# A change to a kernel

A Trainium2 kernel in Tile for eight cores. Each change is traced through the code before it is run; then its result is given, and at the end why.

## The inputs

From the reference program:

~~~python
kernel_name = 'mk_macaron_d1_jaxref_r4_d1dc18'
~~~

The reference program's inputs, by name, type and shape, before any split over the cores:

~~~text
L0_attn_x: bfloat16 [16, 512, 256]
L0_attn_Wq: bfloat16 [256, 256]
L0_attn_bq: bfloat16 [256]
L0_attn_Wk: bfloat16 [256, 256]
L0_attn_bk: bfloat16 [256]
L0_attn_Wv: bfloat16 [256, 256]
L0_attn_bv: bfloat16 [256]
L0_attn_Wo: bfloat16 [256, 256]
L0_attn_bo: bfloat16 [256]
L0_ffn_sim_matrix: bfloat16 [256, 16]
L0_ffn_gates: bfloat16 [16]
L0_ffn_q_proj: bfloat16 [16, 256, 64]
L0_ffn_k_proj: bfloat16 [16, 256, 64]
L0_ffn_v_proj: bfloat16 [16, 256, 64]
L0_ffn_o_proj: bfloat16 [16, 64, 256]
~~~

## The kernel

This version passes the check below. Parts that the changes do not touch are left out, as marked.

~~~python
import math
import concourse.bass as bass
import concourse.tile as tile
from concourse import mybir
from concourse.masks import make_identity, make_causal_mask
F32 = mybir.dt.float32
BF = mybir.dt.bfloat16
I16 = mybir.dt.int16
U16 = mybir.dt.uint16
ACT = mybir.ActivationFunctionType
ALU = mybir.AluOpType
AX = mybir.AxisListType
NCORES = 8
NB = 2
L = 512
C = 256
NE = 16
HD = 64
NH = 16
TOPK = 31
LN2 = math.log(2.0)
SC = 7168.0
BIG = 128.0
LO, HI = 10240.0, 12032.0
MAGIC = 12582912.0
TG = TOPK - 0.5
K1 = SC / ((HI - LO) * 62.0)
K2 = SC / 180.0
def input_shard_spec():
    return {"L0_attn_x": (("core_a", "core_b", "hbm"), None, None)}
def bc(ap, shape):
    return ap.to_broadcast(shape)
def kernel(tc, ins, outs):
    nc = tc.nc
    out = outs[0]
    from contextlib import ExitStack
    with ExitStack() as es:
        es.enter_context(nc.allow_low_precision(reason="bf16 operands"))
        es.enter_context(nc.allow_non_contiguous_dma(reason="small weight loads"))
        K(tc, ins, out, es).run()
class K:
    def __init__(self, tc, ins, out, es):
        self.tc, self.nc, self.ins, self.out = tc, tc.nc, ins, out
        self.const = es.enter_context(tc.tile_pool(name="const", bufs=1))
        self.big = es.enter_context(tc.tile_pool(name="bigsb", bufs=1))
        self.wk = es.enter_context(tc.tile_pool(name="wk", bufs=1))
        self.sm = es.enter_context(tc.tile_pool(name="sm", bufs=2))
        self.ab = es.enter_context(tc.tile_pool(name="ab", bufs=2))
        self.pe = es.enter_context(tc.tile_pool(name="pe", bufs=2, space=bass.MemoryType.PSUM))
        self.pd = es.enter_context(tc.tile_pool(name="pd", bufs=2, space=bass.MemoryType.PSUM))
        self.pm = es.enter_context(tc.tile_pool(name="pmm", bufs=2, space=bass.MemoryType.PSUM))
        self.pf = es.enter_context(tc.tile_pool(name="pf", bufs=2, space=bass.MemoryType.PSUM))
    def pse(self, shape=(128, 512), dt=F32):
        return self.pe.tile(list(shape), dt, tag="pe", name="pe")
    def psd(self, shape=(128, 512), dt=F32):
        return self.pd.tile(list(shape), dt, tag="pd", name="pd")
    def psm(self, shape=(128, 512), dt=F32):
        return self.pm.tile(list(shape), dt, tag="pm", name="pm")
    def psf(self, tag):
        return self.pf.tile([128, 512], F32, tag=tag, name=tag)
    def setup(self):
        nc, ins, const = self.nc, self.ins, self.const
# ... lines 63 to 65 left out
        self.xin = self.ab.tile([128, 8, C], BF, name="xin", tag="MN")
        sim = const.tile([128, 2, NE], BF, name="sim")
        gt = const.tile([1, NE], BF, name="gt")
        self.wqk = const.tile([128, 2, NE, 128], BF, name="wqk")
        self.wv = const.tile([128, 2, NE, HD], BF, name="wv")
        self.wo_e = const.tile([128, 8, C], BF, name="wo_e")
# ... lines 72 to 80 left out
        self.ident = const.tile([128, 128], BF, name="ident")
# ... lines 82 to 85 left out
        self.causal = const.tile([128, 128], BF, name="causal")
        make_causal_mask(nc, self.causal[:], -30000.0)
        wnat = self.ab.tile([128, 4, 2, C], BF, name="wnat", tag="MN")
        bqb = const.tile([128, 4], BF, name="bqb")
        nc.vector.memset(bqb[:], 0.0)
        bvc = const.tile([128, 2], BF, name="bvc")
        bo = const.tile([1, C], BF, name="bo")
# ... lines 93 to 101 left out
        self.X = [self.big.tile([128, 4, C], F32, name=f"X{b}") for b in range(NB)]
        for b in range(NB):
            (nc.vector if b == 0 else nc.gpsimd).tensor_copy(out=self.X[b][:], in_=self.xin[:, b * 4:b * 4 + 4, :])
        self.epsb = const.tile([128, 1], F32, name="epsb")
        nc.vector.memset(self.epsb[:], 1e-5)
        self.nbias = const.tile([128, 1], F32, name="nbias")
        nc.vector.memset(self.nbias[:], 20.0 * LN2)
        self.nbias2 = const.tile([128, 1], F32, name="nbias2")
        nc.vector.memset(self.nbias2[:], 20.0 * LN2 - math.log(16.0))
        self.tiny = const.tile([128, 1], F32, name="tiny")
        nc.vector.memset(self.tiny[:], 1e-18)
        self.flag = const.tile([128, 16], F32, name="flag")
        nc.vector.memset(self.flag[:], 0.0)
        self.dmax = const.tile([128, 16], F32, name="dmax")
        nc.vector.memset(self.dmax[:], 0.0)
        self.iota8 = const.tile([128, 8], F32, name="iota8")
        for i in range(8):
            nc.vector.memset(self.iota8[:, i:i + 1], float(i))
        self.bd = const.tile([128, 128], BF, name="bd")
# ... lines 121 to 123 left out
        self.hm = const.tile([128, 4, 128], BF, name="hm")
# ... lines 125 to 127 left out
        ones = const.tile([128, 128], BF, name="ones")
        nc.vector.memset(ones[:], 1.0)
        self.ones = ones
        self.sel = const.tile([16, 16, 128], BF, name="sel")
        nc.vector.tensor_copy(out=self.sel[:], in_=self.ident[0:16, 0:16].unsqueeze(2).to_broadcast([16, 16, 128]))
        simf = const.tile([128, 2, NE], F32, name="simf")
        nc.vector.tensor_copy(out=simf[:], in_=sim[:])
        simsqf = const.tile([128, 2, NE], F32, name="simsqf")
        nc.vector.tensor_mul(out=simsqf[:], in0=simf[:], in1=simf[:])
        onesf = const.tile([128, 128], F32, name="onesf")
        nc.vector.memset(onesf[:], 1.0)
        ps = self.psm()
        for ct in range(2):
            nc.tensor.matmul(ps[:, 0:NE], onesf[:], simsqf[:, ct, :], start=(ct == 0), stop=(ct == 1))
        ss = const.tile([128, NE], F32, name="ss")
# ... lines 143 to 145 left out
        self.simn = const.tile([128, 2, NE], BF, name="simn")
        nc.vector.tensor_mul(out=self.simn[:], in0=simf[:], in1=ss[:].unsqueeze(1).to_broadcast([128, 2, NE]))
        ps = self.psm()
        nc.tensor.matmul(ps[:, 0:NE], ones[0:1, :], gt[:], start=True, stop=True)
        self.sig = const.tile([128, NE], F32, name="sig")
# ... lines 151 to 154 left out
    def setup_attn(self):
        nc, const = self.nc, self.const
        wnat, bqb, bvc, bo = self.raw
        self.wqT = const.tile([128, 2, 4, 4, 32], BF, name="wqT")
        self.wkT = const.tile([128, 2, 4, 4, 32], BF, name="wkT")
        nc.vector.memset(self.wqT[:], 0.0)
        nc.vector.memset(self.wkT[:], 0.0)
        self.wvT = const.tile([128, 2, C], BF, name="wvT")
        self.woT = const.tile([128, 2, C], BF, name="woT")
# ... lines 164 to 176 left out
        self.bq4 = const.tile([128, 4], F32, name="bq4")
        nc.vector.tensor_scalar_mul(out=self.bq4[:], in0=bqb[:], scalar1=0.25)
        ps = self.psm()
        for ct in range(2):
            nc.tensor.matmul(ps[0:1, 0:C], bvc[:, ct:ct + 1], self.woT[:, ct, :], start=(ct == 0), stop=(ct == 1))
        self.brow = const.tile([1, C], BF, name="brow")
        nc.vector.tensor_add(out=self.brow[:], in0=ps[0:1, 0:C], in1=bo[:])
    def layernorm_T(self, b, want_rn):
        nc = self.nc
        X = self.X[b]
        st = self.sm.tile([128, 4, 6], F32, tag="st", name="st")
        mv = self.sm.tile([128, 4, 2], F32, tag="mv", name="mv")
# ... lines 189 to 191 left out
        lnv = self.sm.tile([128, 4], F32, tag="lnv", name="lnv")
        rstd = self.sm.tile([128, 4], F32, tag="rstd", name="rstd")
# ... lines 194 to 196 left out
        if want_rn:
            u = self.sm.tile([128, 4], F32, tag="u", name="u")
            rn = self.sm.tile([128, 4], F32, tag="rn", name="rn")
# ... lines 200 to 204 left out
        xn = self.wk.tile([128, 4, C], BF, tag="xn", name="xn", bufs=1)
# ... lines 206 to 208 left out
        ps = self.psm((128, 2, L), BF)
# ... lines 210 to 212 left out
        hT = self.wk.tile([128, 2, L], BF, tag="hT", name="hT", bufs=2)
        nc.vector.tensor_copy(out=hT[:], in_=ps[:])
        return hT, rn
    def ffn(self, b, acc=None):
        nc = self.nc
        hT, rn = self.layernorm_T(b, True)
        ps = self.psm()
# ... lines 220 to 224 left out
        def gtile(nm, dt=F32):
            return self.sm.tile(S4, dt, tag=nm, name=nm, bufs=2)
# ... lines 227 to 230 left out
        m8 = self.sm.tile([128, 4, 8], F32, tag="m8", name="m8")
        for t in range(4):
            nc.vector.max(out=m8[:, t, :], in_=lg[:, t, :])
        gm = self.sm.tile([128, 4], F32, tag="gm", name="gm")
        nc.vector.tensor_scalar_max(out=gm[:], in0=m8[:, :, 0], scalar1=0.0)
        inact = self.sm.tile([128, 4], F32, tag="inact", name="inact")
# ... lines 237 to 240 left out
        M = gtile("M")
# ... lines 242 to 247 left out
        sm_ = self.sm.tile([128, 4], F32, tag="sm_", name="sm_")
# ... lines 249 to 255 left out
        rwT = self.wk.tile([16, L], BF, tag="rwT", name="rwT")
        nc.vector.tensor_copy(out=rwT[:], in_=pst[:])
        psqk, psv = [(acc or self.psm)() for _ in range(2)]
        G = {}
        def scale(e):
            rwb = self.wk.tile([128, L], BF, tag="rwb", name="rwb", bufs=2)
            psr = self.pse()
            nc.tensor.matmul(psr[:], self.sel[:, e, :], rwT[:], start=True, stop=True)
            nc.scalar.copy(out=rwb[:], in_=psr[:])
            G[e] = self.wk.tile([128, 2, L], BF, tag="G", name="G", bufs=2)
            nc.vector.tensor_mul(out=G[e][:], in0=hT[:], in1=rwb[:].unsqueeze(1).to_broadcast([128, 2, L]))
        scale(0)
        scale(1)
        for e in range(NE):
            if e + 2 < NE:
                scale(e + 2)
            for ct in range(2):
                first, last = (e == 0 and ct == 0), (e == 15 and ct == 1)
                nc.tensor.matmul(psqk[:], self.wqk[:, ct, e, :], G[e][:, ct, :], start=first, stop=last)
                for t in range(4):
                    nc.tensor.matmul(psv[:, t * HD:(t + 1) * HD], G[e][:, ct, t * 128:(t + 1) * 128], self.wv[:, ct, e, :],
                                     start=(first and t == 0), stop=last, skip_group_check=True)
            if e % 2:
                yield
        qk = self.wk.tile([128, L], BF, tag="qk", name="qk")
        nc.scalar.copy(out=qk[:], in_=psqk[:])
        v2 = self.wk.tile([128, 4, 2, HD], BF, tag="v2", name="v2")
        nc.vector.tensor_copy(out=v2[:], in_=psv[:, 0:256].rearrange("p (t d) -> p t d", d=HD).unsqueeze(2).to_broadcast([128, 4, 2, HD]))
        psk = self.psm()
        nc.tensor.matmul(psk[0:64, :], self.ident[64:128, 64:128], qk[64:128, :], start=True, stop=True)
        kT = self.wk.tile([64, L], BF, tag="kT", name="kT")
        nc.scalar.mul(out=kT[:], in_=psk[0:64, :], mul=0.125)
        PT = self.ab.tile([128, 4, L], BF, tag="D", name="PT", bufs=16)
        for qt in range(4):
            n = (qt + 1) * 128
            pss = self.pse()
            nc.tensor.matmul(pss[:, 0:n], qk[0:64, qt * 128:(qt + 1) * 128], kT[:, 0:n], start=True, stop=False)
            nc.tensor.matmul(pss[:, n - 128:n], self.ident[:], self.causal[:], start=False, stop=True)
            nm = self.sm.tile([128, 1], F32, tag="nm", name="nm")
            nc.vector.tensor_reduce(out=nm[:], in_=pss[:, 0:n], axis=AX.X, op=ALU.max, negate=True)
            P = self.wk.tile([128, L], BF, tag="P", name="P", bufs=2)
            rs = self.sm.tile([128, 1], F32, tag="rs", name="rs")
            nc.scalar.activation(out=P[:, 0:n], in_=pss[:, 0:n], func=ACT.Exp, bias=nm[:], accum_out=rs[:])
            nc.vector.reciprocal(out=rs[:], in_=rs[:])
            nc.vector.tensor_scalar_mul(out=P[:, 0:n], in0=P[:, 0:n], scalar1=rs[:])
            pt = self.psm((128, 4, 128), BF)
            for kt in range(qt + 1):
                nc.tensor.transpose(pt[:, kt, :], P[:, kt * 128:(kt + 1) * 128], self.ident[:])
            nc.vector.tensor_copy(out=PT[:, 0:qt + 1, qt * 128:(qt + 1) * 128], in_=pt[:, 0:qt + 1, :])
            yield
        psa = self.psm()
        for kt in range(4):
            nc.tensor.matmul(psa[:, kt * 128:L], v2[:, kt, :, :].rearrange("p a b -> p (a b)"), PT[:, kt, kt * 128:L],
                             start=(kt == 0), stop=(kt == 3))
        aT = self.wk.tile([128, L], BF, tag="aT", name="aT")
        nc.scalar.copy(out=aT[:], in_=psa[:])
        pso = [(acc or self.psm)() for _ in range(2)]
        mx = {}
        def mix(kt):
            psr = self.pse()
            nc.tensor.matmul(psr[:], self.sel[:].rearrange("p e n -> p (e n)")[:, kt * 256 + 64:kt * 256 + 192], rwT[:], start=True, stop=True)
            rwb2 = self.wk.tile([128, L], BF, tag="rwb", name="rwb2", bufs=2)
            nc.scalar.copy(out=rwb2[:], in_=psr[:])
            mx[kt] = self.wk.tile([128, L], BF, tag="mx", name="mx", bufs=2)
            nc.vector.tensor_mul(out=mx[kt][:], in0=aT[:], in1=rwb2[:])
        mix(0)
        mix(1)
        for kt in range(8):
# ... lines 324 to 333 left out
    def attn_begin(self, b):
        nc = self.nc
        hT, _ = self.layernorm_T(b, False)
        VA = self.wk.tile([128, 4, NH, 17], BF, tag="VA", name="VA", bufs=2)
# ... lines 338 to 346 left out
        hs = self.sm.tile([128, 2], F32, tag="hs", name="hs")
        nc.vector.reduce_sum(out=hs[:], in_=hT[:], axis=AX.X)
        nc.vector.tensor_scalar_mul(out=hs[:], in0=hs[:], scalar1=1.0 / L)
        hC = self.wk.tile([128, 2, L], BF, tag="hC", name="hC", bufs=1)
        for ct in range(2):
            nc.vector.tensor_scalar(out=hC[:, ct, :], in0=hT[:, ct, :], scalar1=hs[:, ct:ct + 1], scalar2=None, op0=ALU.subtract)
        return dict(b=b, hT=hT, hC=hC, VA=VA, P=[])
    def project(self, B):
        nc, wk, hT, hC = self.nc, self.wk, B["hT"], B["hC"]
        QT, KT, cbd = [], [], []
        for g in range(4):
            QT.append(wk.tile([128, L], BF, tag="QT", name="QT", bufs=8))
            KT.append(wk.tile([128, L], BF, tag="KT", name="KT", bufs=8))
            psq = self.psm()
            for ct in range(2):
                nc.tensor.matmul(psq[:], self.wqT[:, ct, g, :, :].rearrange("p a b -> p (a b)"), hT[:, ct, :], start=(ct == 0), stop=(ct == 1))
            nc.scalar.activation(out=QT[g][:], in_=psq[:], func=ACT.Identity, scale=0.25, bias=self.bq4[:, g:g + 1])
            psk = self.psm()
            for ct in range(2):
                nc.tensor.matmul(psk[:], self.wkT[:, ct, g, :, :].rearrange("p a b -> p (a b)"), hC[:, ct, :], start=(ct == 0), stop=(ct == 1))
            nc.vector.tensor_copy(out=KT[g][:], in_=psk[:])
            if g % 2:
                yield
        Kn = self.ab.tile([128, 4, L], BF, tag="D", name="Kn", bufs=16)
        for t in range(4):
            psn = self.psm()
            for ct in range(2):
                nc.tensor.matmul(psn[:], hC[:, ct, t * 128:(t + 1) * 128], self.wkT[:, ct, :, :, :].rearrange("p g a b -> p (g a b)"),
                                 start=(ct == 0), stop=(ct == 1))
            if t % 2:
                nc.scalar.copy(out=Kn[:, t, :], in_=psn[:])
            else:
                nc.vector.tensor_copy(out=Kn[:, t, :], in_=psn[:])
        yield
        for g in range(4):
            psc = self.psm()
            for t in range(4):
                nc.tensor.matmul(psc[:, 0:128], Kn[:, t, g * 128:(g + 1) * 128], Kn[:, t, g * 128:(g + 1) * 128], start=(t == 0), stop=(t == 3))
            cbd.append(wk.tile([128, 128], BF, tag="cbd", name="cbd", bufs=4))
            nc.vector.scalar_tensor_tensor(out=cbd[g][:], in0=psc[:, 0:128], scalar=1.0 / L, in1=self.bd[:], op0=ALU.mult, op1=ALU.mult)
        yield
        for g in range(4):
            psy = self.psm()
            nc.tensor.matmul(psy[:], cbd[g][:], QT[g][:], start=True, stop=True)
            Z = wk.tile([128, L], BF, tag="pj", name="Z", bufs=3)
            nc.vector.tensor_mul(out=Z[:], in0=psy[:], in1=QT[g][:])
            psz = self.psm()
            nc.tensor.matmul(psz[:], self.bd[:], Z[:], start=True, stop=True)
            rs = wk.tile([128, L], BF, tag="pj", name="rsd", bufs=3)
            nc.scalar.activation(out=rs[:], in_=psz[:], func=ACT.Ln, bias=self.tiny[:])
            rsb = wk.tile([128, L], BF, tag="pj", name="rsb", bufs=3)
            nc.scalar.activation(out=rsb[:], in_=rs[:], func=ACT.Exp, scale=-0.5)
            QN = wk.tile([128, L], BF, tag="QN", name="QN", bufs=6)
            nc.vector.tensor_mul(out=QN[:], in0=QT[g][:], in1=rsb[:])
            B["P"].append(dict(QT=QT[g], QN=QN, KT=KT[g]))
            yield
    def per_head(self, Q, qt, tag, bufs):
        t = self.wk.tile([128, 4, 128], BF, tag=tag, name=tag, bufs=bufs)
        self.nc.gpsimd.tensor_tensor(out=t[:], in0=Q[:, qt * 128:(qt + 1) * 128].unsqueeze(1).to_broadcast([128, 4, 128]),
                                     in1=self.hm[:], op=ALU.mult)
        return t
    def s16(self, nm, bufs=2):
        return self.sm.tile([128, 16], F32, tag=nm, name=nm, bufs=bufs)
    def fold(self, fo, base, w, M, first, last):
        n = L // w
        for c in range(n):
            self.nc.tensor.matmul(fo[:, base:base + 4 * w].rearrange("p (t k) -> p t k", t=4), self.ident[:],
                                  M[:, :, c * w:(c + 1) * w], start=(first and c == 0), stop=(last and c == n - 1), skip_group_check=True)
    def gen_score(self, st):
        nc, ts, tt, stt = self.nc, self.ts, self.tt, self.stt
        D = [self.ab.tile([128, 4, L], I16, tag="D", name="D", bufs=16) for _ in range(4)]
        st["D"] = D
        fo = self.psf("fo")
        qt, P = st["qt"], st["B"]["P"]
        for hg in range(4):
            while len(P) <= hg:
                yield
            KT = P[hg]["KT"]
            Qh = self.per_head(P[hg]["QN"], qt, "QNh", 3)
            for j in range(4):
                ps = self.psd()
                nc.tensor.matmul(ps[:], Qh[:, j, :], KT[:], start=True, stop=True)
                nc.scalar.activation(out=D[hg][:, j, :], in_=ps[:], func=ACT.Copy, scale=SC)
            yield
            M = self.ab.tile([128, 4, L], BF, tag="M", name="M", bufs=2)
            ts(out=M[:], in0=D[hg][:], scalar1=LO, scalar2=HI, op0=ALU.max, op1=ALU.min)
            self.fold(fo, hg * 128, 32, M, hg == 0, hg == 3)
            yield
        ta = self.s16("ta")
        nc.vector.reduce_sum(out=ta[:], in_=fo[:].rearrange("p (t k) -> p t k", t=16), axis=AX.X)
        ts(out=ta[:], in0=ta[:], scalar1=K1, scalar2=float(round((LO + HI) / 2 - K1 * (L * LO + TG * (HI - LO))) + MAGIC), op0=ALU.mult, op1=ALU.add)
        ts(out=ta[:], in0=ta[:], scalar1=-MAGIC, scalar2=None, op0=ALU.add)
        st["ta"] = ta
    def narrow(self, st):
        nc, ts, tt, stt = self.nc, self.ts, self.tt, self.stt
        D, ta = st["D"], st["ta"]
        fo = self.psf("fo")
        for j in range(4):
            M = self.ab.tile([128, 4, L], BF, tag="M", name="M", bufs=2)
            for i in range(4):
                k = j * 4 + i
                ts(out=M[:, i, :], in0=D[j][:, i, :], scalar1=ta[:, k:k + 1], scalar2=None, op0=ALU.is_ge)
            self.fold(fo, j * 128, 32, M, j == 0, j == 3)
            if j % 2:
                yield
        ca = self.s16("ca")
        nc.vector.reduce_sum(out=ca[:], in_=fo[:].rearrange("p (t k) -> p t k", t=16), axis=AX.X)
        nb = self.s16("nb")
        stt(out=nb[:], in0=ca[:], scalar=K2, in1=ta[:], op0=ALU.mult, op1=ALU.add)
        ts(out=nb[:], in0=nb[:], scalar1=-1.0, scalar2=float(round(TG * K2) + MAGIC), op0=ALU.mult, op1=ALU.add)
        ts(out=nb[:], in0=nb[:], scalar1=-MAGIC, scalar2=0.5, op0=ALU.add, op1=ALU.add)
        st["nb"] = nb
    def select(self, st):
        nc, ts, tt, stt = self.nc, self.ts, self.tt, self.stt
        D, nb = st["D"], st["nb"]
        acc, dv, sg, of, ix = [self.s16(n) for n in ("acc", "dv", "sg", "of", "ix")]
        m8 = self.sm.tile([128, 16, 8], F32, tag="m8s", name="m8s")
        for k in range(16):
            jk = self.wk.tile([128, L], BF, tag="jk", name="jk", bufs=1)
            nc.scalar.activation(out=jk[:], in_=D[k // 4][:, k % 4, :], func=ACT.Sign, bias=nb[:, k:k + 1], accum_out=acc[:, k:k + 1])
            if k % 8 == 7:
                yield
        for hf in range(2):
            a, d, g, o, x, n = [t[:, 8 * hf:8 * hf + 8] for t in (acc, dv, sg, of, ix, nb)]
            ts(out=g, in0=a, scalar1=2 * TG - L, scalar2=-2.0, op0=ALU.is_ge, op1=ALU.mult)
            ts(out=d, in0=a, scalar1=0.5, scalar2=L / 2 - TG, op0=ALU.mult, op1=ALU.add)
            ts(out=g, in0=g, scalar1=1.0, scalar2=None, op0=ALU.add)
            stt(out=x, in0=d, scalar=-1.0, in1=d, op0=ALU.mult, op1=ALU.max)
            tt(out=o, in0=g, in1=n, op=ALU.mult)
            ts(out=o, in0=o, scalar1=-0.5, scalar2=None, op0=ALU.add)
            for k2 in range(4 * hf, 4 * hf + 4):
                y = self.ab.tile([128, 2, L], I16, tag="y", name="y", bufs=2)
                for i in range(2):
                    k = 2 * k2 + i
                    nc.gpsimd.tensor_scalar(out=y[:, i, :], in0=D[k // 4][:, k % 4, :], scalar1=sg[:, k:k + 1], scalar2=of[:, k:k + 1], op0=ALU.mult, op1=ALU.add)
                    nc.vector.max(out=m8[:, k, :], in_=y[:, i, :].bitcast(U16))
                if k2 % 2:
                    yield
        oh = self.sm.tile([128, 16, 8], F32, tag="oh", name="oh")
        stt(out=oh[:], in0=ix[:].unsqueeze(2).to_broadcast([128, 16, 8]), scalar=-0.5,
            in1=self.iota8[:].unsqueeze(1).to_broadcast([128, 16, 8]), op0=ALU.add, op1=ALU.is_equal)
        tt(out=oh[:], in0=oh[:], in1=m8[:], op=ALU.mult)
        T = self.s16("T")
        nc.vector.reduce_sum(out=T[:], in_=oh[:], axis=AX.X)
        nb = self.s16("nb")
        ts(out=T[:], in0=T[:], scalar1=-65536.0, scalar2=None, op0=ALU.add)
        stt(out=nb[:], in0=of[:], scalar=-1.0, in1=of[:], op0=ALU.mult, op1=ALU.min)
        tt(out=self.flag[:], in0=self.flag[:], in1=T[:], op=ALU.min)
        tt(out=self.flag[:], in0=self.flag[:], in1=nb[:], op=ALU.min)
        tt(out=T[:], in0=T[:], in1=of[:], op=ALU.subtract)
        tt(out=T[:], in0=T[:], in1=sg[:], op=ALU.mult)
        st["T"] = T
    def gen_attend(self, st):
        nc, ts, tt, stt = self.nc, self.ts, self.tt, self.stt
        b, qt, D, T, P, VA = st["B"]["b"], st["qt"], st["D"], st["T"], st["B"]["P"], st["B"]["VA"]
        ctx = self.wk.tile([128, C], BF, tag="ctx", name="ctx", bufs=2)
        for hg in range(4):
            KT = P[hg]["KT"]
            Qh = self.per_head(P[hg]["QT"], qt, "QTh", 2)
            MN = self.ab.tile([128, 4, L], BF, tag="MN", name="MN", bufs=2)
            for j in range(4):
                k = hg * 4 + j
                ts(out=MN[:, j, :], in0=D[hg][:, j, :], scalar1=T[:, k:k + 1], scalar2=-BIG, op0=ALU.is_lt, op1=ALU.mult)
            ET = self.ab.tile([128, 4, L], BF, tag="ET", name="ET", bufs=2)
            for kt in range(4):
                ps = self.pse()
                nc.tensor.matmul(ps[:], KT[:, kt * 128:(kt + 1) * 128], Qh[:].rearrange("p a b -> p (a b)"), start=True, stop=True)
                for j in range(4):
                    nc.tensor.matmul(ps[:, j * 128:(j + 1) * 128], MN[:, j, kt * 128:(kt + 1) * 128], self.ident[:], start=False, stop=True,
                                     skip_group_check=True)
                nc.scalar.activation(out=ET[:, kt, :], in_=ps[:], func=ACT.Exp)
                if kt % 2:
                    yield
            av = self.psm()
            for j in range(4):
                for kt in range(4):
                    nc.tensor.matmul(av[:, j * 17:j * 17 + 17], ET[:, kt, j * 128:(j + 1) * 128], VA[:, kt, hg * 4 + j, :],
                                     start=(kt == 0), stop=(kt == 3))
            avv = av[:, 0:68].rearrange("p (h d) -> p h d", h=4)
            dm = self.dmax[:, hg * 4:hg * 4 + 4]
            tt(out=dm, in0=avv[:, :, 16], in1=dm, op=ALU.max)
            rc = self.sm.tile([128, 4], F32, tag="rc4", name="rc4")
            nc.vector.reciprocal(out=rc[:], in_=avv[:, :, 16])
            nc.vector.tensor_mul(out=ctx[:, hg * 64:hg * 64 + 64].rearrange("p (h d) -> p h d", h=4), in0=avv[:, :, 0:16],
                                 in1=rc[:].unsqueeze(2).to_broadcast([128, 4, 16]))
        yield
        ps = self.psm((128, 2, 128), BF)
        for ct in range(2):
            nc.tensor.transpose(ps[:, ct, :], ctx[:, ct * 128:(ct + 1) * 128], self.ident[:])
        cT = self.wk.tile([128, 2, 128], BF, tag="cTt", name="cTt", bufs=2)
        nc.scalar.copy(out=cT[:], in_=ps[:])
        pso = self.psm((128, C))
        for ct in range(2):
            nc.tensor.matmul(pso[:], cT[:, ct, :], self.woT[:, ct, :], start=(ct == 0), stop=False)
        nc.tensor.matmul(pso[:], self.ones[0:1, :], self.brow[:], start=False, stop=True)
        xs = self.X[b][:, qt, :]
        nc.vector.tensor_add(out=xs, in0=pso[:], in1=xs)
    def ffn_tile(self, b, t, kv, mine):
        nc = self.nc
        X = self.X[b][:, t, :]
        sm, wk = self.sm, self.wk
        def small(nm, n, dt=F32):
            return sm.tile([128, n], dt, tag=nm + "t", name=nm + "t", bufs=2)
        st, mv, lnv, rstd, u, rn = small("st", 6), small("mv", 2), small("lnv", 1), small("rstd", 1), small("u", 1), small("rn", 1)
        nc.vector.bn_stats(out=st[:], in_=X)
        nc.vector.bn_aggr(out=mv[:], in_=st[:])
        nc.scalar.activation(out=lnv[:], in_=mv[:, 1:2], func=ACT.Ln, bias=self.epsb[:])
        nc.scalar.activation(out=rstd[:], in_=lnv[:], func=ACT.Exp, scale=-0.5)
        xn = wk.tile([128, C], BF, tag="xnt", name="xnt")
        nc.vector.tensor_scalar(out=xn[:], in0=X, scalar1=mv[:, 0:1], scalar2=rstd[:], op0=ALU.subtract, op1=ALU.mult)
        nc.vector.tensor_mul(out=u[:], in0=rstd[:], in1=rstd[:])
        nc.vector.tensor_mul(out=u[:], in0=u[:], in1=mv[:, 1:2])
        nc.vector.tensor_scalar_max(out=u[:], in0=u[:], scalar1=1e-24 / 256.0)
        nc.scalar.activation(out=u[:], in_=u[:], func=ACT.Ln, scale=float(2.0 ** 40))
        nc.scalar.activation(out=rn[:], in_=u[:], func=ACT.Exp, scale=-0.5, bias=self.nbias2[:])
        ps = self.psm((128, 2, 128), BF)
        for ct in range(2):
            nc.tensor.transpose(ps[:, ct, :], xn[:, ct * 128:(ct + 1) * 128], self.ident[:])
        hT = wk.tile([128, 2, 128], BF, tag="hTt", name="hTt")
        nc.vector.tensor_copy(out=hT[:], in_=ps[:])
        yield
        ps = self.psm()
        for ct in range(2):
            nc.tensor.matmul(ps[:, 0:NE], hT[:, ct, :], self.simn[:, ct, :], start=(ct == 0), stop=(ct == 1))
        lg, fb, M, ex = small("lg", NE), small("fb", NE), small("M", NE), small("ex", NE)
        m8, gm, inact, s_ = small("m8", 8), small("gm", 1), small("inact", 1), small("s_", 1)
        nc.vector.scalar_tensor_tensor(out=lg[:], in0=ps[:, 0:NE], scalar=rn[:], in1=self.sig[:], op0=ALU.mult, op1=ALU.subtract)
        nc.vector.max(out=m8[:], in_=lg[:])
        nc.vector.tensor_scalar_max(out=gm[:], in0=m8[:, 0:1], scalar1=0.0)
        nc.vector.tensor_single_scalar(out=inact[:], in_=m8[:, 0:1], scalar=0.0, op=ALU.is_le)
        nc.vector.tensor_scalar(out=fb[:], in0=lg[:], scalar1=m8[:, 1:2], scalar2=inact[:], op0=ALU.is_ge, op1=ALU.mult)
        nc.vector.scalar_tensor_tensor(out=M[:], in0=lg[:], scalar=0.0, in1=fb[:], op0=ALU.is_gt, op1=ALU.max)
        nc.vector.tensor_scalar(out=ex[:], in0=lg[:], scalar1=0.0, scalar2=gm[:], op0=ALU.max, op1=ALU.subtract)
        nc.scalar.activation(out=ex[:], in_=ex[:], func=ACT.Exp)
        nc.vector.tensor_mul(out=ex[:], in0=ex[:], in1=M[:])
        nc.vector.reduce_sum(out=s_[:], in_=ex[:], axis=AX.X)
        nc.vector.reciprocal(out=s_[:], in_=s_[:])
        rw = small("rw", NE, BF)
        nc.vector.tensor_scalar_mul(out=rw[:], in0=ex[:], scalar1=s_[:])
        pst = self.psm((16, 128), BF)
        nc.tensor.transpose(pst[:], rw[:], self.ident[:])
        rwT = wk.tile([16, 128], BF, tag="rwTt", name="rwTt")
        nc.vector.tensor_copy(out=rwT[:], in_=pst[:])
        yield
        pq = self.psm()
        G = {}
        def scale(c):
            psr = self.pse((128, 4, 128))
            for i in range(4):
                nc.tensor.matmul(psr[:, i, :], self.sel[:, 4 * c + i, :], rwT[:], start=True, stop=True)
            rwb = wk.tile([128, 4, 128], BF, tag="rwb", name="rwbt", bufs=2)
            nc.scalar.copy(out=rwb[:], in_=psr[:])
            G[c] = wk.tile([128, 2, 4, 128], BF, tag="G", name="Gt", bufs=2)
            nc.vector.tensor_mul(out=G[c][:], in0=hT[:].unsqueeze(2).to_broadcast([128, 2, 4, 128]),
                                 in1=rwb[:].unsqueeze(1).to_broadcast([128, 2, 4, 128]))
        scale(0)
        scale(1)
        for c in range(4):
            if c + 2 < 4:
                scale(c + 2)
            for i in range(4):
                for ct in range(2):
                    e = 4 * c + i
                    first, last = (e == 0 and ct == 0), (e == 15 and ct == 1)
                    nc.tensor.matmul(pq[:, 0:128], self.wqk[:, ct, e, :], G[c][:, ct, i, :], start=first, stop=last, skip_group_check=True)
                    nc.tensor.matmul(pq[:, 128:128 + HD], G[c][:, ct, i, :], self.wv[:, ct, e, :], start=False, stop=last, skip_group_check=True)
            yield
        kT, v2 = kv[0], kv[1]
        qk = wk.tile([128, 128], BF, tag="qkt", name="qkt")
        nc.scalar.copy(out=qk[:], in_=pq[:, 0:128])
        nc.vector.tensor_copy(out=v2[:, t, :, :], in_=pq[:, 128:128 + HD].unsqueeze(1).to_broadcast([128, 2, HD]))
        psk = self.psm()
        nc.tensor.matmul(psk[0:64, 0:128], self.ident[64:128, 64:128], qk[64:128, :], start=True, stop=True)
        nc.scalar.mul(out=kT[:, t * 128:(t + 1) * 128], in_=psk[0:64, 0:128], mul=0.125)
        n = (t + 1) * 128
        pss = self.pse()
        nc.tensor.matmul(pss[:, 0:n], qk[0:64, :], kT[:, 0:n], start=True, stop=False)
        nc.tensor.matmul(pss[:, n - 128:n], self.ident[:], self.causal[:], start=False, stop=True)
        nm, rs = small("nm", 1), small("rs", 1)
        nc.vector.tensor_reduce(out=nm[:], in_=pss[:, 0:n], axis=AX.X, op=ALU.max, negate=True)
        P = wk.tile([128, L], BF, tag="P", name="Pt", bufs=2)
        nc.scalar.activation(out=P[:, 0:n], in_=pss[:, 0:n], func=ACT.Exp, bias=nm[:], accum_out=rs[:])
        nc.vector.reciprocal(out=rs[:], in_=rs[:])
        nc.vector.tensor_scalar_mul(out=P[:, 0:n], in0=P[:, 0:n], scalar1=rs[:])
        pt = self.psm((128, 4, 128), BF)
        for kt in range(t + 1):
            nc.tensor.transpose(pt[:, kt, :], P[:, kt * 128:(kt + 1) * 128], self.ident[:])
        PT = wk.tile([128, 4, 128], BF, tag="PTt", name="PTt")
        nc.vector.tensor_copy(out=PT[:, 0:t + 1, :], in_=pt[:, 0:t + 1, :])
        psa = self.psm()
        for kt in range(t + 1):
            nc.tensor.matmul(psa[:, 0:128], v2[:, kt, :, :].rearrange("p a b -> p (a b)"), PT[:, kt, :], start=(kt == 0), stop=(kt == t))
        aT = wk.tile([128, 128], BF, tag="aTt", name="aTt")
        nc.scalar.copy(out=aT[:], in_=psa[:, 0:128])
        yield
        pso = self.psm((128, C))
        mx = {}
        for c in range(2):
            psr = self.pse((128, 4, 128))
            for i in range(4):
                kt = 4 * c + i
                nc.tensor.matmul(psr[:, i, :], self.sel[:].rearrange("p e n -> p (e n)")[:, kt * 256 + 64:kt * 256 + 192], rwT[:], start=True, stop=True)
            rwb = wk.tile([128, 4, 128], BF, tag="rwb", name="rwb2t", bufs=2)
            nc.scalar.copy(out=rwb[:], in_=psr[:])
            mx[c] = wk.tile([128, 4, 128], BF, tag="mx", name="mxt", bufs=2)
            nc.vector.tensor_mul(out=mx[c][:], in0=aT[:].unsqueeze(1).to_broadcast([128, 4, 128]), in1=rwb[:])
        for kt in range(8):
            nc.tensor.matmul(pso[:], mx[kt // 4][:, kt % 4, :], self.wo_e[:, kt, :], start=(kt == 0), stop=(kt == 7))
        nc.vector.scalar_tensor_tensor(out=mine, in0=pso[:], scalar=0.5, in1=X, op0=ALU.mult, op1=ALU.add)
    def unsafe(self):
        nc, ts, tt = self.nc, self.ts, self.tt
        f = self.sm.tile([128, 2], F32, tag="f", name="f")
        nc.vector.tensor_reduce(out=f[:, 0:1], in_=self.flag[:], axis=AX.X, op=ALU.min)
        nc.vector.tensor_reduce(out=f[:, 1:2], in_=self.dmax[:], axis=AX.X, op=ALU.max)
        ts(out=f[:, 0:1], in0=f[:, 0:1], scalar1=-16383.0, scalar2=None, op0=ALU.is_lt)
        ts(out=f[:, 1:2], in0=f[:, 1:2], scalar1=1e26, scalar2=None, op0=ALU.is_gt)
        fb = self.sm.tile([128, 1], BF, tag="fb1", name="fb1")
        tt(out=fb[:], in0=f[:, 0:1], in1=f[:, 1:2], op=ALU.max)
        fw = self.sm.tile([128, 16], BF, tag="fw", name="fw", bufs=1)
        nc.vector.tensor_copy(out=fw[:], in_=fb[:].to_broadcast([128, 16]))
        fall = self.sm.tile([128, 8, 16], BF, tag="fall", name="fall", bufs=1)
        with self.tc.collective(replica_groups=[list(range(8))], shared_outs=[fall[:]], sems=1) as cc:
            (recv,) = cc.sems
            cc.remote_dma_broadcast_einops(fall[:], fw[:], remote_sem=recv, repeat="R p f -> S p R f")
            cc.wait_inc(recv, 16, acquire=[fall[:]])
        return fall
    def unsafe_register(self, fall, last):
        nc = self.nc
        one = self.sm.tile([128, 1], BF, tag="late", name="late", bufs=1)
        self.ts(out=one[:], in0=last[:, 0:1].bitcast(I16), scalar1=-40000.0, scalar2=None, op0=ALU.is_ge)
        ps = self.psm()
        nc.tensor.matmul(ps[0:1, 0:128], one[:], fall[:].rearrange("p r f -> p (r f)"), start=True, stop=True)
        fm = self.sm.tile([1, 1], F32, tag="fm", name="fm", bufs=1)
        nc.vector.tensor_reduce(out=fm[:], in_=ps[0:1, 0:128], axis=AX.X, op=ALU.max)
        fi = self.sm.tile([1, 1], mybir.dt.int32, tag="fi", name="fi", bufs=1)
        nc.vector.tensor_copy(out=fi[:], in_=fm[:])
        return nc.values_load(fi[0:1, 0:1], min_val=0, max_val=128)
    def attend_exact(self, st):
        nc = self.nc
        g, QT, KT, VA, ctx = st["g"], st["QT"], st["KT"], st["B"]["VA"], st["ctx"]
        av = self.psf("fo")
        for j in range(4):
            r = slice(32 * j, 32 * j + 32)
            for qt in range(4):
                ps = self.psd()
                nc.tensor.matmul(ps[:], QT[r, qt * 128:(qt + 1) * 128], KT[r, :], start=True, stop=True)
                S = self.ab.tile([128, L], F32, tag="D", name="S", bufs=16)
                nc.scalar.copy(out=S[:], in_=ps[:])
                m8 = self.sm.tile([128, 4, 8], F32, tag="sel8", name="sel8", bufs=1)
                S2 = self.ab.tile([128, L], F32, tag="D", name="S2", bufs=16)
# ... lines 697 to 701 left out
                nm = self.sm.tile([128, 1], F32, tag="nm", name="nm")
                nc.vector.tensor_scalar_mul(out=nm[:], in0=m8[:, 0, 0:1], scalar1=-1.0)
                E = self.ab.tile([128, L], BF, tag="M", name="E", bufs=2)
                nc.scalar.activation(out=E[:], in_=S[:], func=ACT.Exp, bias=nm[:])
                EM = self.ab.tile([128, L], BF, tag="MN", name="EM", bufs=2)
# ... lines 707 to 710 left out
                ET = self.ab.tile([128, 4, 128], BF, tag="ET", name="ET", bufs=2)
# ... lines 712 to 716 left out
    def normalise(self, av, g, ctx):
        nc = self.nc
        avv = av[:, 0:272].rearrange("p (t j d) -> p t j d", t=4, j=4)
        rc = self.sm.tile([128, 16], F32, tag="rc", name="rc")
        nc.vector.reciprocal(out=rc[:].rearrange("p (t j) -> p t j", t=4), in_=avv[:, :, :, 16])
        nc.vector.tensor_mul(out=ctx[:, :, 64 * g:64 * g + 64].rearrange("p t (j d) -> p t j d", j=4), in0=avv[:, :, :, 0:16],
                             in1=rc[:].rearrange("p (t j) -> p t j", t=4).unsqueeze(3).to_broadcast([128, 4, 4, 16]))
    def redo(self, drain):
        nc = self.nc
        for b in range(NB):
            x0 = self.ab.tile([128, 4, C], BF, tag="MN", name="x0", bufs=2)
            nc.sync.dma_start(out=x0[:], in_=self.ins["L0_attn_x"][b, :, :].rearrange("(t p) c -> p t c", p=128))
            nc.vector.tensor_copy(out=self.X[b][:], in_=x0[:])
            drain(self.ffn(b))
            B = self.attn_begin(b)
            ctx = self.ab.tile([128, 4, C], BF, tag="D", name="ctxe", bufs=16)
            drain(self.project(B))
            for g in range(4):
                self.attend_exact(dict(g=g, B=B, ctx=ctx, **B["P"][g]))
            self.attn_out(b, ctx)
            drain(self.ffn(b))
            self.gather(b)
    def attn_out(self, b, ctx):
        nc = self.nc
        ps = self.psm((128, 2, L), BF)
# ... lines 742 to 744 left out
        cT = self.wk.tile([128, 2, L], BF, tag="hT", name="cT", bufs=2)
# ... lines 746 to 756 left out
    def gather(self, b):
        mine = self.wk.tile([128, 4, C], BF, tag="xn", name=f"mine{b}", bufs=1)
        self.nc.vector.tensor_copy(out=mine[:], in_=self.X[b][:])
        for t in range(4):
            self.gather_tile(b, t, mine[:, t, :])
    def gather_tile(self, b, t, mine):
        nc, tc = self.nc, self.tc
        ov = self.out.rearrange("(r b) (t p) c -> b t p r c", b=2, p=128)
        every = self.ab.tile([128, 8, C], BF, tag="D", name=f"every{b}{t}", bufs=16)
        with tc.collective(replica_groups=[list(range(8))], shared_outs=[every[:]], sems=1) as cc:
            (recv,) = cc.sems
            cc.remote_dma_broadcast_einops(every[:], mine, remote_sem=recv, repeat="R p f -> S p R f")
            cc.wait_inc(recv, 16, acquire=[every[:]])
        eng = nc.sync if t % 2 == 0 else nc.scalar
        eng.dma_start(out=ov[b, t, :, :, :], in_=every[:])
    def run(self):
        nc = self.nc
        self.ts, self.tt, self.stt = nc.vector.tensor_scalar, nc.vector.tensor_tensor, nc.vector.scalar_tensor_tensor
        self.setup()
        sts = {}
        mine = []
        def drain(*gens):
            gens = list(gens)
            while gens:
                for gn in list(gens):
                    try:
                        next(gn)
                    except StopIteration:
                        gens.remove(gn)
        drain(self.ffn(0))
        self.setup_attn()
        B = {0: self.attn_begin(0)}
        def second():
            yield from self.ffn(1)
            B[1] = self.attn_begin(1)
            yield
            yield from self.project(B[1])
        bg = []
        for it in range(12):
            gens = []
            if it == 0:
                gens.append(self.project(B[0]))
            if it == 1:
                bg = [second()]
            if it == 4:
                drain(*bg)
                bg = []
            if 0 <= it - 2 < 8:
                gens.append(self.select(sts[it - 2]))
            if 0 <= it - 1 < 8:
                gens.append(self.narrow(sts[it - 1]))
            if it < 8:
                sts[it] = dict(qt=it % 4, B=B[it // 4])
                gens.append(self.gen_score(sts[it]))
            if 0 <= it - 3 < 8:
                gens.append(self.gen_attend(sts[it - 3]))
            if it in (4, 8):
                kv = [self.wk.tile([64, L], BF, tag="kTb", name="kTb"), self.wk.tile([128, 4, 2, HD], BF, tag="v2b", name="v2b")]
                mine.append(self.wk.tile([128, 4, C], BF, tag=("xn", "hC")[len(mine)], name=f"minet{it}"))
            if it >= 4:
                gens.append(self.ffn_tile(it // 4 - 1, it % 4, kv, mine[-1][:, it % 4, :]))
            while gens:
                for gn in gens + bg:
                    if next(gn, 1) == 1:
                        (gens if gn in gens else bg).remove(gn)
            if it == 10:
                for k in range(7):
                    self.gather_tile(k // 4, k % 4, mine[k // 4][:, k % 4, :])
                fall = self.unsafe()
        self.gather_tile(1, 3, mine[1][:, 3, :])
        with self.tc.If(self.unsafe_register(fall, mine[1][:, 3, :]) > 0):
            self.redo(drain)
~~~

## The check

Each version is built for the chip and then run in the instruction-level simulator with its race detector on. The run must end, and the outputs must be finite and agree with the reference within bounds. A version can fail by a data race, a semaphore race, a deadlock, NaN or inf, wrong values, a read of memory that it has not written, or a refusal by the build. The simulator fills memory that was never written with NaN and refuses most reads of bytes that still belong to an earlier tile. Tile gives a tile its slot at its first write; tiles of one tag take their slots in the order in which the code first writes them, while other ready work may be reordered; a deadlock over slots is found when the kernel is built.

## Change 1, to the kernel above

~~~diff
--- before.py
+++ after.py
@@ -293,7 +293,7 @@
             nc.tensor.matmul(pss[:, n - 128:n], self.ident[:], self.causal[:], start=False, stop=True)
             nm = self.sm.tile([128, 1], F32, tag="nm", name="nm")
             nc.vector.tensor_reduce(out=nm[:], in_=pss[:, 0:n], axis=AX.X, op=ALU.max, negate=True)
-            P = self.wk.tile([128, L], BF, tag="P", name="P", bufs=2)
+            P = self.wk.tile([128, L], BF, tag="P", name="P", bufs=1)
             rs = self.sm.tile([128, 1], F32, tag="rs", name="rs")
             nc.scalar.activation(out=P[:, 0:n], in_=pss[:, 0:n], func=ACT.Exp, bias=nm[:], accum_out=rs[:])
             nc.vector.reciprocal(out=rs[:], in_=rs[:])
@@ -447,8 +447,7 @@
                 k = j * 4 + i
                 ts(out=M[:, i, :], in0=D[j][:, i, :], scalar1=ta[:, k:k + 1], scalar2=None, op0=ALU.is_ge)
             self.fold(fo, j * 128, 32, M, j == 0, j == 3)
-            if j % 2:
-                yield
+            yield
         ca = self.s16("ca")
         nc.vector.reduce_sum(out=ca[:], in_=fo[:].rearrange("p (t k) -> p t k", t=16), axis=AX.X)
         nb = self.s16("nb")
@@ -464,7 +463,7 @@
         for k in range(16):
             jk = self.wk.tile([128, L], BF, tag="jk", name="jk", bufs=1)
             nc.scalar.activation(out=jk[:], in_=D[k // 4][:, k % 4, :], func=ACT.Sign, bias=nb[:, k:k + 1], accum_out=acc[:, k:k + 1])
-            if k % 8 == 7:
+            if k % 4 == 3:
                 yield
         for hf in range(2):
             a, d, g, o, x, n = [t[:, 8 * hf:8 * hf + 8] for t in (acc, dv, sg, of, ix, nb)]
@@ -496,27 +495,11 @@
         tt(out=T[:], in0=T[:], in1=of[:], op=ALU.subtract)
         tt(out=T[:], in0=T[:], in1=sg[:], op=ALU.mult)
         st["T"] = T
-    def gen_attend(self, st):
+    def gen_attend(self, st, late):
         nc, ts, tt, stt = self.nc, self.ts, self.tt, self.stt
         b, qt, D, T, P, VA = st["B"]["b"], st["qt"], st["D"], st["T"], st["B"]["P"], st["B"]["VA"]
         ctx = self.wk.tile([128, C], BF, tag="ctx", name="ctx", bufs=2)
-        for hg in range(4):
-            KT = P[hg]["KT"]
-            Qh = self.per_head(P[hg]["QT"], qt, "QTh", 2)
-            MN = self.ab.tile([128, 4, L], BF, tag="MN", name="MN", bufs=2)
-            for j in range(4):
-                k = hg * 4 + j
-                ts(out=MN[:, j, :], in0=D[hg][:, j, :], scalar1=T[:, k:k + 1], scalar2=-BIG, op0=ALU.is_lt, op1=ALU.mult)
-            ET = self.ab.tile([128, 4, L], BF, tag="ET", name="ET", bufs=2)
-            for kt in range(4):
-                ps = self.pse()
-                nc.tensor.matmul(ps[:], KT[:, kt * 128:(kt + 1) * 128], Qh[:].rearrange("p a b -> p (a b)"), start=True, stop=True)
-                for j in range(4):
-                    nc.tensor.matmul(ps[:, j * 128:(j + 1) * 128], MN[:, j, kt * 128:(kt + 1) * 128], self.ident[:], start=False, stop=True,
-                                     skip_group_check=True)
-                nc.scalar.activation(out=ET[:, kt, :], in_=ps[:], func=ACT.Exp)
-                if kt % 2:
-                    yield
+        def values(hg, ET):
             av = self.psm()
             for j in range(4):
                 for kt in range(4):
@@ -529,6 +512,27 @@
             nc.vector.reciprocal(out=rc[:], in_=avv[:, :, 16])
             nc.vector.tensor_mul(out=ctx[:, hg * 64:hg * 64 + 64].rearrange("p (h d) -> p h d", h=4), in0=avv[:, :, 0:16],
                                  in1=rc[:].unsqueeze(2).to_broadcast([128, 4, 16]))
+        for hg in range(4):
+            KT = P[hg]["KT"]
+            Qh = self.per_head(P[hg]["QT"], qt, "QTh", 2)
+            MN = self.ab.tile([128, 4, L], BF, tag="MN", name="MN", bufs=2)
+            for j in range(4):
+                k = hg * 4 + j
+                ts(out=MN[:, j, :], in0=D[hg][:, j, :], scalar1=T[:, k:k + 1], scalar2=-BIG, op0=ALU.is_lt, op1=ALU.mult)
+            ET = self.ab.tile([128, 4, L], BF, tag="ET", name="ET", bufs=2)
+            for kt in range(4):
+                ps = self.psd() if late and kt % 2 else self.pse()
+                nc.tensor.matmul(ps[:], KT[:, kt * 128:(kt + 1) * 128], Qh[:].rearrange("p a b -> p (a b)"), start=True, stop=True)
+                for j in range(4):
+                    nc.tensor.matmul(ps[:, j * 128:(j + 1) * 128], MN[:, j, kt * 128:(kt + 1) * 128], self.ident[:], start=False, stop=True,
+                                     skip_group_check=True)
+                nc.scalar.activation(out=ET[:, kt, :], in_=ps[:], func=ACT.Exp)
+                if kt == 1 and hg:
+                    values(hg - 1, prev)
+                if kt % 2:
+                    yield
+            prev = ET
+        values(3, prev)
         yield
         ps = self.psm((128, 2, 128), BF)
         for ct in range(2):
@@ -541,7 +545,7 @@
         nc.tensor.matmul(pso[:], self.ones[0:1, :], self.brow[:], start=False, stop=True)
         xs = self.X[b][:, qt, :]
         nc.vector.tensor_add(out=xs, in0=pso[:], in1=xs)
-    def ffn_tile(self, b, t, kv, mine):
+    def ffn_tile(self, b, t, kv, mine, late):
         nc = self.nc
         X = self.X[b][:, t, :]
         sm, wk = self.sm, self.wk
@@ -552,6 +556,7 @@
         nc.vector.bn_aggr(out=mv[:], in_=st[:])
         nc.scalar.activation(out=lnv[:], in_=mv[:, 1:2], func=ACT.Ln, bias=self.epsb[:])
         nc.scalar.activation(out=rstd[:], in_=lnv[:], func=ACT.Exp, scale=-0.5)
+        yield
         xn = wk.tile([128, C], BF, tag="xnt", name="xnt")
         nc.vector.tensor_scalar(out=xn[:], in0=X, scalar1=mv[:, 0:1], scalar2=rstd[:], op0=ALU.subtract, op1=ALU.mult)
         nc.vector.tensor_mul(out=u[:], in0=rstd[:], in1=rstd[:])
@@ -562,7 +567,8 @@
         ps = self.psm((128, 2, 128), BF)
         for ct in range(2):
             nc.tensor.transpose(ps[:, ct, :], xn[:, ct * 128:(ct + 1) * 128], self.ident[:])
-        hT = wk.tile([128, 2, 128], BF, tag="hTt", name="hTt")
+        yield
+        hT = wk.tile([128, 2, 128], BF, tag="hTt", name="hTt", bufs=2)
         nc.vector.tensor_copy(out=hT[:], in_=ps[:])
         yield
         ps = self.psm()
@@ -578,6 +584,7 @@
         nc.vector.scalar_tensor_tensor(out=M[:], in0=lg[:], scalar=0.0, in1=fb[:], op0=ALU.is_gt, op1=ALU.max)
         nc.vector.tensor_scalar(out=ex[:], in0=lg[:], scalar1=0.0, scalar2=gm[:], op0=ALU.max, op1=ALU.subtract)
         nc.scalar.activation(out=ex[:], in_=ex[:], func=ACT.Exp)
+        yield
         nc.vector.tensor_mul(out=ex[:], in0=ex[:], in1=M[:])
         nc.vector.reduce_sum(out=s_[:], in_=ex[:], axis=AX.X)
         nc.vector.reciprocal(out=s_[:], in_=s_[:])
@@ -585,10 +592,13 @@
         nc.vector.tensor_scalar_mul(out=rw[:], in0=ex[:], scalar1=s_[:])
         pst = self.psm((16, 128), BF)
         nc.tensor.transpose(pst[:], rw[:], self.ident[:])
-        rwT = wk.tile([16, 128], BF, tag="rwTt", name="rwTt")
+        yield
+        rwT = wk.tile([16, 128], BF, tag="rwTt", name="rwTt", bufs=2)
         nc.vector.tensor_copy(out=rwT[:], in_=pst[:])
         yield
-        pq = self.psm()
+        while kv[2] < t:
+            yield
+        pq = self.psf("fo") if late else self.psm()
         G = {}
         def scale(c):
             psr = self.pse((128, 4, 128))
@@ -618,16 +628,18 @@
         psk = self.psm()
         nc.tensor.matmul(psk[0:64, 0:128], self.ident[64:128, 64:128], qk[64:128, :], start=True, stop=True)
         nc.scalar.mul(out=kT[:, t * 128:(t + 1) * 128], in_=psk[0:64, 0:128], mul=0.125)
+        kv[2] += 1
         n = (t + 1) * 128
         pss = self.pse()
         nc.tensor.matmul(pss[:, 0:n], qk[0:64, :], kT[:, 0:n], start=True, stop=False)
         nc.tensor.matmul(pss[:, n - 128:n], self.ident[:], self.causal[:], start=False, stop=True)
         nm, rs = small("nm", 1), small("rs", 1)
         nc.vector.tensor_reduce(out=nm[:], in_=pss[:, 0:n], axis=AX.X, op=ALU.max, negate=True)
-        P = wk.tile([128, L], BF, tag="P", name="Pt", bufs=2)
+        P = wk.tile([128, L], BF, tag="P", name="Pt", bufs=1)
         nc.scalar.activation(out=P[:, 0:n], in_=pss[:, 0:n], func=ACT.Exp, bias=nm[:], accum_out=rs[:])
         nc.vector.reciprocal(out=rs[:], in_=rs[:])
         nc.vector.tensor_scalar_mul(out=P[:, 0:n], in0=P[:, 0:n], scalar1=rs[:])
+        yield
         pt = self.psm((128, 4, 128), BF)
         for kt in range(t + 1):
             nc.tensor.transpose(pt[:, kt, :], P[:, kt * 128:(kt + 1) * 128], self.ident[:])
@@ -792,7 +804,7 @@
             yield
             yield from self.project(B[1])
         bg = []
-        for it in range(12):
+        for it in range(8):
             gens = []
             if it == 0:
                 gens.append(self.project(B[0]))
@@ -801,28 +813,46 @@
             if it == 4:
                 drain(*bg)
                 bg = []
-            if 0 <= it - 2 < 8:
+                mine.append(self.wk.tile([128, 4, C], BF, tag="xn", name="mine0"))
+                kv = self.new_kv()
+            if 0 <= it - 2:
                 gens.append(self.select(sts[it - 2]))
-            if 0 <= it - 1 < 8:
+            if 0 <= it - 1:
                 gens.append(self.narrow(sts[it - 1]))
-            if it < 8:
-                sts[it] = dict(qt=it % 4, B=B[it // 4])
-                gens.append(self.gen_score(sts[it]))
-            if 0 <= it - 3 < 8:
-                gens.append(self.gen_attend(sts[it - 3]))
-            if it in (4, 8):
-                kv = [self.wk.tile([64, L], BF, tag="kTb", name="kTb"), self.wk.tile([128, 4, 2, HD], BF, tag="v2b", name="v2b")]
-                mine.append(self.wk.tile([128, 4, C], BF, tag=("xn", "hC")[len(mine)], name=f"minet{it}"))
+            sts[it] = dict(qt=it % 4, B=B[it // 4])
+            gens.append(self.gen_score(sts[it]))
+            if 0 <= it - 3:
+                gens.append(self.gen_attend(sts[it - 3], False))
             if it >= 4:
-                gens.append(self.ffn_tile(it // 4 - 1, it % 4, kv, mine[-1][:, it % 4, :]))
+                gens.append(self.ffn_tile(0, it % 4, kv, mine[0][:, it % 4, :], False))
             while gens:
                 for gn in gens + bg:
                     if next(gn, 1) == 1:
                         (gens if gn in gens else bg).remove(gn)
-            if it == 10:
-                for k in range(7):
-                    self.gather_tile(k // 4, k % 4, mine[k // 4][:, k % 4, :])
-                fall = self.unsafe()
-        self.gather_tile(1, 3, mine[1][:, 3, :])
+        mine.append(self.wk.tile([128, 4, C], BF, tag="hC", name="mine1"))
+        kv = self.new_kv()
+        N, S, A, F = "N", "S", "A", "F"
+        work = [(N, 7, []), (S, 6, []), (A, 5, []), (S, 7, [(N, 7)]), (A, 6, [(S, 6)]), (A, 7, [(S, 7)]), (F, 0, [(N, 7)])]
+        work += [(F, t, [(A, 4 + t), (F, t - 2)]) for t in range(1, 4)]
+        done, on = {(F, -1)}, {}
+        while len(done) <= len(work):
+            for kind, i, need in work:
+                key = (kind, i)
+                if key in done or not all(n in done for n in need):
+                    continue
+                if key not in on:
+                    on[key] = {N: lambda: self.narrow(sts[i]), S: lambda: self.select(sts[i]), A: lambda: self.gen_attend(sts[i], True),
+                               F: lambda: self.ffn_tile(1, i, kv, mine[1][:, i, :], True)}[kind]()
+                if next(on[key], 1) == 1:
+                    done.add(key)
+                    if key == (S, 7):
+                        for t in range(4):
+                            self.gather_tile(0, t, mine[0][:, t, :])
+                    if key == (A, 7):
+                        fall = self.unsafe()
+        for t in range(4):
+            self.gather_tile(1, t, mine[1][:, t, :])
         with self.tc.If(self.unsafe_register(fall, mine[1][:, 3, :]) > 0):
             self.redo(drain)
+    def new_kv(self):
+        return [self.wk.tile([64, L], BF, tag="kTb", name="kTb"), self.wk.tile([128, 4, 2, HD], BF, tag="v2b", name="v2b"), 0]
~~~

### Trace

1. Hunks in order.
 - `ffn`: tag "P" goes from 2 slots to 1.
 - `narrow`: a yield after each `j`, so 4 yields. `select`: a yield every 4 heads, so 4 + 4 yields.
 - `gen_attend`: the AV product moves into `values(hg, ET)`, run one head group late; when `late`, odd `kt` takes bank tag "pd".
 - `ffn_tile`: new yields, some between a PSUM write and its copy out; tags "hTt" and "rwTt" get 2 slots, "P" gets 1; `while kv[2] < t: yield`; `pq` comes from tag "fo" when late.
 - `run`: the loop stops at 8, a work list replaces iterations 8 to 11, gathers go 4 + 4 around `unsafe`, and `new_kv` is added.

2. Work list control. `done` starts with `(F, -1)`, and `work` has 7 + 3 = 10 items. `while len(done) <= len(work)` ends at 11. F1 needs `(F, -1)`, present. The lambdas use `i` but are called at once, so `i` is current. `next(...)` gives None on a yield and 1 at the end. This closes.

3. Is the state there at the start? Iteration 7 runs select(5), narrow(6), score(7), attend(4) and F(0,3) to their ends. N7 reads `ta` of 7; S6 reads `nb` of 6; A5 reads `T` of 5; F0 reads `X[1][:, 0, :]` after A4. S7 waits for N7, A6 for S6, A7 for S7, and F1 to F3 for A5 to A7. Every key read has its writer.

4. Rounds, by hand.
 - N7 has 4 yields and ends in round 5, where S7 and F0 start (later in the list).
 - S6 has 8 yields and ends in round 9. A6 starts there.
 - A5 has 9 yields and ends in round 10; its `values(3, prev)` runs in call 9, ahead of A6's first call in that round.
 - S7 ends in round 13, and A7 starts there. A6 is then at call 5.
 - F1 runs from round 10; F0 has 12 yields and ends in round 17. A6 ends in 18, A7 in 22. F2 starts in 18, F3 in 22.

5. ET has 2 slots. Within one attend, is the delayed `values` a cycle? The tile for hg 2 needs hg 0's slot, and `values(0)` is written in hg 1's step, so it precedes. With A6 and A7 together: round 13 has e6_2 and, after `values(1)` of A6, e7_0. In round 15 e6_3 wants a slot while e6_2 and e7_0 hold both; `values(2, e6_2)` is written after e6_3's first exp.

6. Does that inversion lock? `values(2)` reads e6_2 and VA, and writes `av` in "pm", `dmax` and `ctx`. It reads nothing of e6_3. Between e6_3's first write and `av` the code takes no other "pm" tile, so all earlier "pm" tiles come from code before e6_3. Ready work may go ahead, so `values(2)` runs, frees e6_2, and e6_3 gets its slot. e7_1 then waits for another slot; `values(0, e7_0)` frees one likewise. The passing `scale(c + 2)` has the same shape: G[c+2] waits for G[c]'s matmuls, which are written later. No cycle is found so far.

7. Could "pm" be held by something that needs those blocked exps? The blocked exps hold "pe" and "pd" banks. "pm" is held over a yield by F's `ps` (until the `hT` copy) and `pst` (until the `rwT` copy). Those copies need only "hTt" or "rwTt" slots, 2 each, and at most two F generators live, since F(t) needs F(t-2). F1's `pst` runs from round 14 to 15, and its copy needs no "pe". `pso` is first written after its `psr` tiles, which precede it in the code. In the 8-iteration loop `pq` holds one "pm" slot, and `av` cycles through the other; no held `ps` of the same F overlaps `pq`. Closed.

8. "pd" late: `gen_score` has ended, so the two slots serve A5, A6 and A7. `start=True` over 512 columns, then adds, the same as before. The ScalarE exp reads it; legal.

9. "fo" late: score(7)'s and N7's folds are earlier in code; F0's `pq` is in round 11. F1's waits for `kv[2] >= 1`, incremented after both `qk` and `v2` read `pq` (round 15), so F1 takes it in round 16. Two slots suffice. The `pq` start flag clears the whole bank; the second product at columns 128:192 then overwrites where bits are clear and adds afterwards, as the PSUM accumulation rule of the Trainium skill states.

10. kT and v2: F1 reads `kT[:, 0:256]`; columns 0:128 came from F0 before the counter rose. F2 waits for 2, raised by F1 in round 20; F3 likewise for 3. The rows of `v2` follow the same gate. In the loop each F ends before the next, so the counter equals t. `new_kv` runs once per batch, and its 1-slot tags are freed by F(0,3).

11. "P" with 1 slot: `Pt` is held across one yield until the transposes. F1 reaches its `Pt` at call 11 (round 20), after F0's transposes in round 16. In `ffn` each P is read in its own step. Only "P" tiles with bufs=1 are printed. xnt, qkt, PTt and aTt are written and read within a step.

12. `sm` tags have 2 slots with S6 and S7 overlapping: acc, dv, sg, of, ix and m8s need at most two each. For `nb`: nb6, nb7, temp6, temp7. temp6 needs nb6's release, whose readers are earlier in S6. For `T`: T7 takes T5's slot, last read in A5 call 7. `ctx` has two for A6 and A7. Fine.

13. Pace of `bg` and QN (6 slots for 8 tiles): rounds in iterations 1 to 3 were set by gen_score (9 calls) and attend (10). narrow at 5 and select at 9 do not lengthen them, so the background order against scores keeps its round counts.

14. Gathers. After S7, "D" holds at most sts 6 and 7; sts 4 and 5 are done, so at least 8 of 16 slots are free for `every` (4096 bytes, the size of a D tile). `mine[0]` was finished in iteration 7. `unsafe` follows A7: A6 ended in 18 and S7 in 13, so `flag` and `dmax` are final. `unsafe_register` reads `mine[1][:, 3, :]` after F3. `mine1` uses tag "hC", last read in project(B[1]).

15. Space per partition: hTt adds 512 bytes, rwTt 256, P drops 1024. Net shrink.

16. Parts of ffn, attn_begin and setup are left out; they are not guessed at.

17. Weighing: no fault stands. The riskiest access is e6_3's first write into ET while A6 and A7 overlap, closed by `values(hg - 1, prev)`, which of the two ET tiles reads only the older and so can run ahead. A residual risk is a deadlock over slots at build. The forecast is that the version passes.

Verdict before the run: it passes the check (chance of passing: 82 in 100).

### Result

The version passed the check.

## Why change 1 passed

A near version deadlocked:

~~~text
concourse.bass_interp.DeadlockException: Deadlock detected!
Tile rwTt_7040 (needed by I-7041, InstTensorCopy from kernel.py::597) is waiting for a slot of tag 'rwTt' (without tag= or offset=, a tile's tag is its name) of pool 'wk' (bufs=1); all of that tag's slots are held by rwTt_6573.
If the tiles on a line above must be live at the same time, raise bufs= for their tag or give some of them another tag.
Core 0, ins I-7080, InstMatmult from kernel.py::604 deadlocked waiting for instruction I-7041, InstTensorCopy from kernel.py::597 to complete in instruction I-7080
[cut]
~~~

From that version to this one:

~~~diff
--- before.py
+++ after.py
@@ -294,5 +294,5 @@
             nm = self.sm.tile([128, 1], F32, tag="nm", name="nm")
             nc.vector.tensor_reduce(out=nm[:], in_=pss[:, 0:n], axis=AX.X, op=ALU.max, negate=True)
-            P = self.wk.tile([128, L], BF, tag="P", name="P", bufs=2)
+            P = self.wk.tile([128, L], BF, tag="P", name="P", bufs=1)
             rs = self.sm.tile([128, 1], F32, tag="rs", name="rs")
             nc.scalar.activation(out=P[:, 0:n], in_=pss[:, 0:n], func=ACT.Exp, bias=nm[:], accum_out=rs[:])
@@ -569,5 +569,5 @@
             nc.tensor.transpose(ps[:, ct, :], xn[:, ct * 128:(ct + 1) * 128], self.ident[:])
         yield
-        hT = wk.tile([128, 2, 128], BF, tag="hTt", name="hTt")
+        hT = wk.tile([128, 2, 128], BF, tag="hTt", name="hTt", bufs=2)
         nc.vector.tensor_copy(out=hT[:], in_=ps[:])
         yield
@@ -594,7 +594,9 @@
         nc.tensor.transpose(pst[:], rw[:], self.ident[:])
         yield
-        rwT = wk.tile([16, 128], BF, tag="rwTt", name="rwTt")
+        rwT = wk.tile([16, 128], BF, tag="rwTt", name="rwTt", bufs=2)
         nc.vector.tensor_copy(out=rwT[:], in_=pst[:])
         yield
+        while kv[2] < t:
+            yield
         pq = self.psf("fo") if late else self.psm()
         G = {}
@@ -621,6 +623,4 @@
             yield
         kT, v2 = kv[0], kv[1]
-        while kv[2] < t:
-            yield
         qk = wk.tile([128, 128], BF, tag="qkt", name="qkt")
         nc.scalar.copy(out=qk[:], in_=pq[:, 0:128])
@@ -636,5 +636,5 @@
         nm, rs = small("nm", 1), small("rs", 1)
         nc.vector.tensor_reduce(out=nm[:], in_=pss[:, 0:n], axis=AX.X, op=ALU.max, negate=True)
-        P = wk.tile([128, L], BF, tag="P", name="Pt", bufs=2)
+        P = wk.tile([128, L], BF, tag="P", name="Pt", bufs=1)
         nc.scalar.activation(out=P[:, 0:n], in_=pss[:, 0:n], func=ACT.Exp, bias=nm[:], accum_out=rs[:])
         nc.vector.reciprocal(out=rs[:], in_=rs[:])
~~~

Change 1 makes `ffn_tile` generators overlap. By the list order, F0 runs in rounds 5 to 17 and F1 in rounds 10 to 22. F1 copies `rwT` in round 15, but F0 still reads its own `rwT` in round 17, in the closing `psr` matmuls with `self.sel[:].rearrange(...)`. Two tiles of tag `rwTt` are therefore live together. `tag="rwTt", name="rwTt", bufs=2` holds both, and `(F, t - 2)` keeps a third generator out.

The near version had one slot. Its message says the copy I-7041 waits for the slot held by `rwTt_6573`, and that matmul I-7080 waits for I-7041. I-7080 is the `scale` matmul, which reads the new `rwT`; that the tiles are F1's and F0's is likely. F1's first three `scale` tiles come in round 16, so they stand before F0's closing `psr` tiles in tag "pe" order. F0 then cannot make the reads that would free its `rwT`, and the cycle closes (the "pe" link is likely, since the message is cut).

The rule comes from the settled slot order of Tile and from the message. Moving `while kv[2] < t` before `pq` makes that order explicit but delays nothing in these rounds: F0 runs `kv[2] += 1` in round 15, F1 first reaches the gate in round 16, and F2 and F3 find it open too. The second slot without this move was not run. The near fault is a build deadlock, so nothing reached a chip.

The trace in hindsight. The forecast was right. Step 7 decided it: the copies need "only "hTt" or "rwTt" slots, 2 each, and at most two F generators live", which is the point where the near version deadlocked; step 10 added the gate on `kv[2]`. Step 11 is false where it says "xnt, qkt, PTt and aTt are written and read within a step": `aT` is copied before a yield and read after it, for F0 in rounds 16 and 17. This does no harm, as F1 writes its `aT` only in round 21. The other recounts hold: 12 yields in F0, F0 ending in round 17, F1 passing the gate in round 16, A7 ending in round 22. The pass settles the doubt over ET with two slots in steps 5 and 6.

To carry over. When generators of one function are made to overlap, find for each tile its last read across yields, count how many generators are live then, and check whether a blocked newer tile stands ahead of that last read in another tag's order.
